# Edge-code spill to DRAM: one DMA per supertile on the scalar queue in place of four on the sync queue, with the `spilled` counts rescaled

A Trainium2 kernel in raw Bass, reviewed for correctness before it was run.

## The reference

~~~python
import numpy as np
import jax
import jax.numpy as jnp
def _softmax(x, axis=-1):
    return jax.nn.softmax(x, axis=axis)
def _gelu(x):
    return jax.nn.gelu(x, approximate=True)
def _silu(x):
    return jax.nn.silu(x)
def _sigmoid(x):
    return jax.nn.sigmoid(x)
def _layernorm(x, axis=-1, eps=1e-05):
    m = jnp.mean(x, axis=axis, keepdims=True)
    v = jnp.var(x, axis=axis, keepdims=True)
    return (x - m) / jnp.sqrt(v + eps)
def _scatter_add(tgt, idx, src, axis=0):
    return tgt.at[idx].add(src)
def _segment_sum(src, seg, n):
    return jax.ops.segment_sum(src, seg, n)
kernel_name = 'mk_adj_ffn_d1_adj_r2_529861'
def setup_inputs(seed: int=0):
    np.random.seed(seed)
    _w = jnp.asarray
    def _rec_inputs():
        import jax
        import jax.numpy as jnp
        _gk = jax.random.key(seed)
        x = -0.0005207 + 1.001 * jax.random.normal(jax.random.fold_in(_gk, 1), (4096, 128), jnp.float32)
        _a = jax.random.bernoulli(jax.random.fold_in(_gk, 2), 0.00390625, (4096, 4096))
        _a = jnp.logical_or(_a, jnp.eye(4096, dtype=bool))
        _af = _a.astype(jnp.float32)
        adj = _af
        return (x, adj)
    x, adj = _rec_inputs()
    def _L0_gnn_setup():
        import jax, jax.numpy as jnp
        import numpy as np
        N = 4096
        F = 128
        NEG_INF = -9000000000000000.0
        ALPHA = 0.2
        THRESH = 1e-06
        key = jax.random.key(seed)
        k1, k2, k3, k4 = jax.random.split(key, 4)
        x = jax.random.normal(k1, (N, F), jnp.float32)
        h0 = jax.random.normal(k2, (N, F), jnp.float32)
        limit = float(np.sqrt(6.0 / (2 * F + 1)) * 1.414)
        a = jax.random.uniform(k3, (2 * F, 1), jnp.float32, -limit, limit)
        temp = jnp.zeros((5,), jnp.float32)
        adj = jax.random.bernoulli(k4, 0.005, (N, N)).astype(jnp.float32)
        adj = jnp.maximum(adj, jnp.eye(N, dtype=jnp.float32))
        return {'x': x, 'h0': h0, 'a': a, 'temp': temp, 'adj': adj, 'l': 1}
    _L0_gnn_all = _L0_gnn_setup()
    _L0_gnn_in = {k: v for k, v in _L0_gnn_all.items() if k in ('h0', 'a', 'temp')}
    del _L0_gnn_all
    def _L0_ffn_setup():
        import jax, jax.numpy as jnp
        import numpy as np
        D_MODEL = 128
        D_STATE = 64
        D_CONV = 4
        EXPAND = 2
        HEADDIM = 64
        D_INNER = EXPAND * D_MODEL
        NHEADS = D_INNER // HEADDIM
        CONV_DIM = D_INNER + 2 * D_STATE
        D_IN_PROJ = 2 * D_INNER + 2 * D_STATE + NHEADS
        CHUNK = 128
        EPS = 1e-05
        def segsum(a):
            T = a.shape[-1]
            cs = jnp.cumsum(a, axis=-1)
            ss = cs[..., :, None] - cs[..., None, :]
            mask = jnp.tril(jnp.ones((T, T), dtype=bool))
            return jnp.where(mask, ss, -jnp.inf)
        def mamba2_block(x, W_in, conv_w, conv_b, dt_bias, A_log, D, norm_w, W_out, W_lin, b_lin):
            Bsz, L, _ = x.shape
            zxbcdt = x @ W_in
            z, xBC, dt = jnp.split(zxbcdt, [D_INNER, D_INNER + CONV_DIM], axis=-1)
            xp = jnp.pad(xBC, ((0, 0), (D_CONV - 1, 0), (0, 0)))
            conv = conv_b + sum((xp[:, k:k + L, :] * conv_w[:, k] for k in range(D_CONV)))
            xBC = jax.nn.silu(conv)
            xh, Bmat, Cmat = jnp.split(xBC, [D_INNER, D_INNER + D_STATE], axis=-1)
            dt = jax.nn.softplus(dt + dt_bias)
            A = -jnp.exp(A_log)
            nc = L // CHUNK
            xh = xh.reshape(Bsz, nc, CHUNK, NHEADS, HEADDIM)
            Bc = Bmat.reshape(Bsz, nc, CHUNK, D_STATE)
            Cc = Cmat.reshape(Bsz, nc, CHUNK, D_STATE)
            dtc = dt.reshape(Bsz, nc, CHUNK, NHEADS)
            dA = jnp.einsum('bclh,h->bhcl', dtc, A)
            A_cum = jnp.cumsum(dA, axis=-1)
            Lmat = jnp.exp(segsum(dA))
            xdt = xh * dtc[..., None]
            Y_diag = jnp.einsum('bcln,bcsn,bhcls,bcshp->bclhp', Cc, Bc, Lmat, xdt)
            decay_states = jnp.exp(A_cum[..., -1:] - A_cum)
            states = jnp.einsum('bcln,bhcl,bclhp->bchpn', Bc, decay_states, xdt)
            chunk_decay = jnp.exp(A_cum[..., -1])
            def step(h, inp):
                s, d = inp
                return (h * d[..., None, None] + s, h)
            _, prevs = jax.lax.scan(step, jnp.zeros_like(states[:, 0]), (jnp.moveaxis(states, 1, 0), jnp.moveaxis(chunk_decay, 2, 0)))
            prevs = jnp.moveaxis(prevs, 0, 1)
            Y_off = jnp.einsum('bcln,bchpn,bhcl->bclhp', Cc, prevs, jnp.exp(A_cum))
            Y = (Y_diag + Y_off + xh * D[:, None]).reshape(Bsz, L, D_INNER)
            Y = Y * jax.nn.silu(z)
            Y = Y * jax.lax.rsqrt(jnp.mean(Y * Y, axis=-1, keepdims=True) + EPS) * norm_w
            out = Y @ W_out
            return out @ W_lin + b_lin
        key = jax.random.key(seed)
        ks = jax.random.split(key, 12)
        B, L = (8, 2048)
        def gauss(k, shape, scale):
            return jax.random.normal(k, shape, dtype=jnp.float32) * scale
        return {'x': gauss(ks[0], (B, L, D_MODEL), 1.0), 'W_in': gauss(ks[1], (D_MODEL, D_IN_PROJ), D_MODEL ** (-0.5)), 'conv_w': gauss(ks[2], (CONV_DIM, D_CONV), 0.3), 'conv_b': gauss(ks[3], (CONV_DIM,), 0.1), 'dt_bias': jax.random.uniform(ks[4], (NHEADS,), minval=-4.0, maxval=-1.0), 'A_log': jnp.log(jax.random.uniform(ks[5], (NHEADS,), minval=1.0, maxval=16.0)), 'D': jnp.ones((NHEADS,), jnp.float32), 'norm_w': jnp.ones((D_INNER,), jnp.float32), 'W_out': gauss(ks[6], (D_INNER, D_MODEL), D_INNER ** (-0.5)), 'W_lin': gauss(ks[7], (D_MODEL, D_MODEL), D_MODEL ** (-0.5)), 'b_lin': jnp.zeros((D_MODEL,), jnp.float32)}
    _L0_ffn_all = _L0_ffn_setup()
    _L0_ffn_in = {k: v for k, v in _L0_ffn_all.items() if k in ('W_in', 'conv_w', 'conv_b', 'dt_bias', 'A_log', 'D', 'norm_w', 'W_out', 'W_lin', 'b_lin')}
    del _L0_ffn_all
    return {'x': x, 'adj': adj, 'L0_gnn_h0': _L0_gnn_in['h0'], 'L0_gnn_a': _L0_gnn_in['a'], 'L0_gnn_temp': _L0_gnn_in['temp'], 'L0_ffn_W_in': _L0_ffn_in['W_in'], 'L0_ffn_conv_w': _L0_ffn_in['conv_w'], 'L0_ffn_conv_b': _L0_ffn_in['conv_b'], 'L0_ffn_dt_bias': _L0_ffn_in['dt_bias'], 'L0_ffn_A_log': _L0_ffn_in['A_log'], 'L0_ffn_D': _L0_ffn_in['D'], 'L0_ffn_norm_w': _L0_ffn_in['norm_w'], 'L0_ffn_W_out': _L0_ffn_in['W_out'], 'L0_ffn_W_lin': _L0_ffn_in['W_lin'], 'L0_ffn_b_lin': _L0_ffn_in['b_lin']}
def reference(x, adj, L0_gnn_h0, L0_gnn_a, L0_gnn_temp, L0_ffn_W_in, L0_ffn_conv_w, L0_ffn_conv_b, L0_ffn_dt_bias, L0_ffn_A_log, L0_ffn_D, L0_ffn_norm_w, L0_ffn_W_out, L0_ffn_W_lin, L0_ffn_b_lin):
    import jax
    import jax.numpy as jnp
    def _L0_gnn_ref(x, h0, a, temp, adj, l):
        import jax, jax.numpy as jnp
        import numpy as np
        N = 4096
        F = 128
        NEG_INF = -9000000000000000.0
        ALPHA = 0.2
        THRESH = 1e-06
        Fdim = x.shape[1]
        feat_1 = x @ a[:Fdim]
        feat_2 = x @ a[Fdim:]
        e = jax.nn.leaky_relu(feat_1 + feat_2.T, ALPHA)
        att = jnp.where(adj > 0, e, NEG_INF)
        U = jax.nn.softmax(att, axis=1)
        P = 0.5 * U
        prop_u = U @ x
        rowsum = jnp.sum(U * P, axis=1)
        coe = jax.nn.sigmoid(temp)
        xi = x * rowsum[:, None]
        feat_odd = prop_u - xi
        feat_even = x + prop_u - xi
        feat = coe[2] * feat_odd + (1.0 - coe[2]) * feat_even
        sgn = jnp.sign(feat)
        mod = jnp.abs(feat)
        mod = jnp.where(mod > THRESH, mod - THRESH, 0.0)
        feat = mod * sgn
        pu = U @ feat
        feat_odd2 = feat - coe[3] * pu
        feat_even2 = pu + feat_odd2 * rowsum[:, None]
        feat_odd2 = coe[0] * feat_odd2 + (1.0 - coe[0]) * h0
        out = coe[1] * feat_even2 + (1.0 - coe[1]) * feat_odd2
        return out
    def _L0_ffn_ref(x, W_in, conv_w, conv_b, dt_bias, A_log, D, norm_w, W_out, W_lin, b_lin):
        import jax, jax.numpy as jnp
        import numpy as np
        D_MODEL = 128
        D_STATE = 64
        D_CONV = 4
        EXPAND = 2
        HEADDIM = 64
        D_INNER = EXPAND * D_MODEL
        NHEADS = D_INNER // HEADDIM
        CONV_DIM = D_INNER + 2 * D_STATE
        D_IN_PROJ = 2 * D_INNER + 2 * D_STATE + NHEADS
        CHUNK = 128
        EPS = 1e-05
        def segsum(a):
            T = a.shape[-1]
            cs = jnp.cumsum(a, axis=-1)
            ss = cs[..., :, None] - cs[..., None, :]
            mask = jnp.tril(jnp.ones((T, T), dtype=bool))
            return jnp.where(mask, ss, -jnp.inf)
        def mamba2_block(x, W_in, conv_w, conv_b, dt_bias, A_log, D, norm_w, W_out, W_lin, b_lin):
            Bsz, L, _ = x.shape
            zxbcdt = x @ W_in
            z, xBC, dt = jnp.split(zxbcdt, [D_INNER, D_INNER + CONV_DIM], axis=-1)
            xp = jnp.pad(xBC, ((0, 0), (D_CONV - 1, 0), (0, 0)))
            conv = conv_b + sum((xp[:, k:k + L, :] * conv_w[:, k] for k in range(D_CONV)))
            xBC = jax.nn.silu(conv)
            xh, Bmat, Cmat = jnp.split(xBC, [D_INNER, D_INNER + D_STATE], axis=-1)
            dt = jax.nn.softplus(dt + dt_bias)
            A = -jnp.exp(A_log)
            nc = L // CHUNK
            xh = xh.reshape(Bsz, nc, CHUNK, NHEADS, HEADDIM)
            Bc = Bmat.reshape(Bsz, nc, CHUNK, D_STATE)
            Cc = Cmat.reshape(Bsz, nc, CHUNK, D_STATE)
            dtc = dt.reshape(Bsz, nc, CHUNK, NHEADS)
            dA = jnp.einsum('bclh,h->bhcl', dtc, A)
            A_cum = jnp.cumsum(dA, axis=-1)
            Lmat = jnp.exp(segsum(dA))
            xdt = xh * dtc[..., None]
            Y_diag = jnp.einsum('bcln,bcsn,bhcls,bcshp->bclhp', Cc, Bc, Lmat, xdt)
            decay_states = jnp.exp(A_cum[..., -1:] - A_cum)
            states = jnp.einsum('bcln,bhcl,bclhp->bchpn', Bc, decay_states, xdt)
            chunk_decay = jnp.exp(A_cum[..., -1])
            def step(h, inp):
                s, d = inp
                return (h * d[..., None, None] + s, h)
            _, prevs = jax.lax.scan(step, jnp.zeros_like(states[:, 0]), (jnp.moveaxis(states, 1, 0), jnp.moveaxis(chunk_decay, 2, 0)))
            prevs = jnp.moveaxis(prevs, 0, 1)
            Y_off = jnp.einsum('bcln,bchpn,bhcl->bclhp', Cc, prevs, jnp.exp(A_cum))
            Y = (Y_diag + Y_off + xh * D[:, None]).reshape(Bsz, L, D_INNER)
            Y = Y * jax.nn.silu(z)
            Y = Y * jax.lax.rsqrt(jnp.mean(Y * Y, axis=-1, keepdims=True) + EPS) * norm_w
            out = Y @ W_out
            return out @ W_lin + b_lin
        return mamba2_block(x, W_in, conv_w, conv_b, dt_bias, A_log, D, norm_w, W_out, W_lin, b_lin)
    x = x + _L0_gnn_ref(_layernorm(x, axis=-1), L0_gnn_h0, L0_gnn_a, L0_gnn_temp, adj, 1)
    x = x + _L0_ffn_ref(_layernorm(x, axis=-1)[None], L0_ffn_W_in, L0_ffn_conv_w, L0_ffn_conv_b, L0_ffn_dt_bias, L0_ffn_A_log, L0_ffn_D, L0_ffn_norm_w, L0_ffn_W_out, L0_ffn_W_lin, L0_ffn_b_lin)[0]
    return x
_drawn_inputs = setup_inputs
def setup_inputs(seed=0):
    import zlib
    import numpy as np
    out = dict(_drawn_inputs(seed))
    spreads = {'L0_gnn_temp': (0.0, 0.8),
     'L0_ffn_D': (1.0, 0.2),
     'L0_ffn_norm_w': (1.0, 0.2),
     'L0_ffn_b_lin': (0.0, 0.1)}
    factors = {'L0_ffn_A_log': 7.209}
    for name, (base, spread) in spreads.items():
        noise = np.random.default_rng([zlib.crc32(name.encode()), seed]).standard_normal(out[name].shape)
        drawn = base * np.exp(spread * noise) if base else spread * noise
        out[name] = jnp.asarray(drawn.astype(out[name].dtype))
    for name, factor in factors.items():
        out[name] = (out[name] * factor).astype(out[name].dtype)
    return out
~~~

## The kernel before

This version passed the check below.

Parts that the change does not touch are left out, as marked.

~~~python
from contextlib import ExitStack
import numpy as np
import concourse.bass as bass
from concourse import mybir
F32 = mybir.dt.float32
F32R = mybir.dt.float32r
BF16 = mybir.dt.bfloat16
I8 = mybir.dt.int8
ALU = mybir.AluOpType
ACT = mybir.ActivationFunctionType
AX_X = mybir.AxisListType.X
P = 128
SHIFT = 30.0
THRESH = 1e-06
EPS = 1e-05
HUGE = 1e30
FREE = 2.0
LINK = 127.0
SLOPE = 0.2
def gnn_ffn_kernel(nc, x, adj, h0, a, temp, W_in, conv_w, conv_b, dt_bias, A_log, D, norm_w, W_out, W_lin, b_lin, out):
    N, F = x.shape
    NT = N // P
    IT = 4
    NG = NT // IT
    JB = 8
    NB = NT // JB
    BLOCKS = IT * NB
    JH = NT // BLOCKS
    XC = F + 2
    MASKS = 4
    TRB = 4
    EDGE_SLOTS = 8
    assert F == P and NG % 2 == 0
    x_v = x.rearrange("(t p) f -> p t f", p=P)
    h0_v = h0.rearrange("(t p) f -> t p f", p=P)
    out_v = out.rearrange("(t p) f -> t p f", p=P)
    xt_v = x.rearrange("(t p) f -> t p f", p=P)
    adj_v = adj.rearrange("(g i p) j -> g p i j", i=IT, p=P)
    f1_dram = nc.dram_tensor("f1_tiles", (NT, P), F32, kind="Internal").ap()
    code_dram = nc.dram_tensor("edge_codes", (NT, P, NT * P), I8, kind="Internal").ap()
    with ExitStack() as ctx:
        def sb(name, shape, dt=F32):
            return ctx.enter_context(nc.sbuf_tensor(name, shape, dt))
        def sem(name):
            return ctx.enter_context(nc.semaphore(name))
        def psum(name, shape, dt=F32):
            return ctx.enter_context(nc.psum_tensor(name, shape, dt))
        def shared(name, shape, dt, then):
            with nc.sbuf_tensor(name, shape, dt) as first:
                pass
            return first, *(sb(*t) for t in then)
        adj_in, Y2_0 = shared("adj_in", [P, 4, IT, JH * P], F32, [("Y2_0", [P, JB, 2, 2, F], F32R)])
        edges, Y2_2a = shared("edges", [P, EDGE_SLOTS, IT, P], BF16, [("Y2_2a", [P, JB, 2, F], F32R)])
        code0 = sb("code0", [P, IT, NT * P], I8)
        code1, Y2_3 = shared("code1", [P, IT, NT * P], I8, [("Y2_3", [P, JB, 2, 2, F], F32R)])
        code = [code0, code1]
        maskA = sb("maskA", [P, MASKS, JB * P], F32R)
        maskC = sb("maskC", [P, MASKS, JB * P], F32R)
        ROOM_R = 2 * 4 * P + 2 * P
# ... lines 60 to 124 left out
        DI = W_out.shape[0]
        NH = dt_bias.shape[0]
        HD = DI // NH
        DS = (conv_w.shape[0] - DI) // 2
        TAPS = conv_w.shape[1]
        CB = conv_w.shape[0] // P
        KB = DI // P
# ... lines 132 to 183 left out
        names = """x_in0 x_in1 x_in2 x_in3 small_in temp_in const_ready stats_done rstd_done norm_done norm_late dots_done xT_done xT_copied
            f1col_done sums_done negf_ready fmax_done spread_done shift_done bias_ready ycol_hi ycol_done yA_prod yA_hi yA_done yC_prod yC_hi yC_done roww_done featsum_done colw_done f1_done f1_copied f1_out f1_laid ysum_done colmean_done coef_done
            a1_ready adj_in0 adj_in1 adj_in2 adj_in3 signed tr_done coded maskA_ready maskC_ready mm_done acc_read summed
            spilled scaled_done feat_done pch vch codes_in0 codes_in1 codes_in2 codes_in3 y2_prod y2_prod_pool y2_hi y2_done
            rowx_in0 rowx_in1 base_done x1_done x1b_done stored0 stored1 w_in w_ready w_turned w_copied w_mult w_done
            ln_done rstd2 xn2_ready p_xT p_in p_cum p_g p_s p_y p_yT p_o xT_ready xl_ready in_read
# ... lines 190 to 192 left out
        S = {n: sem(n) for n in names}
        block = ctx.enter_context(nc.Block())
        R1 = NG * BLOCKS
        LEAD = 2
        SLOTS = 4
        STAGES = 5
# ... lines 199 to 204 left out
            def fixed(s_):
                slot(s_, s_ % SLOTS, s_ < NT, s_ + 1 < NT, [0 <= s_ - d < NT for d in range(1, STAGES + 1)])
            for s_ in range(2 * SLOTS):
                fixed(s_)
            with eng.Fori(0, NT // SLOTS - 3) as u:
                for k in range(SLOTS):
                    slot(u * SLOTS + (k + 2 * SLOTS), k, True, True, [True] * STAGES)
            for s_ in range(NT - SLOTS, NT):
                fixed(s_)
        LAST = NT - 1
        spare = code0[:, 0:3].rearrange("p i j -> p (i j)").bitcast(F32)
        zdt_last, ztan_last = spare[:, 0:DI + NH], spare[:, DI + NH:2 * DI + NH]
        conv_last, gate_t_last = (spare[:, 1024 + i * CB * P:1024 + (i + 1) * CB * P].rearrange("p (c w) -> p c w", c=CB) for i in range(2))
        wmix_last = spare[:, 2048:2048 + NH * P].rearrange("p (h w) -> p h w", h=NH)
        def in_banks(c):
            return (accA[0], accC[0]) if isinstance(c, int) and c >= NT - 2 else (ps[2], ps[3])
        def in_buffers(c):
            if isinstance(c, int) and c == LAST:
                return zdt_last, ztan_last, conv_last, gate_t_last
            return zdt, ztan, conv, gate_t
        def mix_of(c):
            return wmix_last if isinstance(c, int) and c == LAST else wmix
        def x_turned(c):
            return accC[1][:, 3 * P:4 * P] if isinstance(c, int) and c == LAST else ps[0][:, 0:P]
        def y_turned(c):
            if isinstance(c, int) and c >= NT - 4:
                return (ps[1] if c == LAST else accC[1])[:, 0:DI]
            return ps[3][:, 0:DI]
        def g_place(c):
            return accA[1][:, 0:P] if isinstance(c, int) and c >= NT - 3 else ps[1][:, 0:P]
        def out_place(c):
            if isinstance(c, int) and c >= NT - 4:
                return (ps[1] if c == LAST else accC[1])[:, DI:DI + F]
            return ps[1][:, P:P + F]
        XCH = 4
        TPC = NT // XCH
        def series(z):
            root = np.sqrt(z)
            return np.where(z > 1e-8, 2 * np.arctanh(root) / np.maximum(root, 1e-9), 2 + 2 * z / 3)
        top = 1.0 / 9.0
        points = top / 2 * (1 - np.cos(np.pi * (np.arange(64) + 0.5) / 64))
        log_c = [float(c) for c in np.polynomial.Polynomial.fit(points, series(points), 5, domain=[0, top]).convert().coef]
        def f1_bank(c):
            return accC[0] if c % 2 else accC[1]
        SPILL_AT = (5, 8, 11, 14)
        F1_AT = 13
        FIRST = [(0, 0), (0, 1), (0, 2), (1, 0), (1, 1), (0, 3), (1, 2), (1, 3)]
        Y2_AT = [[0, 1], [2, 3], [], [4, 5], [6, 7], [8, 9], [], [10, 11], [12, 13], [14, 15], [], [16, 17], [18, 19], [20, 21], [22], [23], [24, 25, 26, 27]]
        @block.sync
        def _(sp):
            def load_x(k):
                sp.dma_start(xn[:, k * TPC:(k + 1) * TPC, :], x_v[:, k * TPC:(k + 1) * TPC, :]).then_inc(S[f"x_in{k}"], 16)
            load_x(0)
            load_x(1)
            sp.dma_start(a2_row, a[F:2 * F].rearrange("f o -> o f").broadcast_to([P, F])).then_inc(S["small_in"], 16)
            sp.dma_start(a_col[:], a[0:F]).then_inc(S["small_in"], 16)
            load_x(2)
            load_x(3)
            def load_adj(G, h, wait=True):
                row = sp.snap(G) if not isinstance(G, int) else G
                if wait:
                    sp.wait_ge(S["signed"], G * BLOCKS + (h - 3))
                src = adj_v[bass.ds(row, 1), :, :, h * JH * P:(h + 1) * JH * P].rearrange("g p i j -> (g p) i j")
                sp.dma_start(adj_in[:, h % 4], src).then_inc(S[f"adj_in{h % 4}"], 16)
            def spill(G, par, it):
                row = sp.snap(G * IT + it) if not isinstance(G, int) else G * IT + it
                sp.wait_ge(S["coded"], (G + 1) * NT)
                sp.dma_start(code_dram[bass.ds(row, 1)].rearrange("i p j -> (i p) j"), code[par][:, it]).then_inc(S["spilled"], 16)
            for h in range(4):
                load_adj(0, h, wait=False)
            sp.dma_start(grow[:, 0:5], temp.rearrange("(o c) -> o c", o=1).broadcast_to([P, 5])).then_inc(S["temp_in"], 16)
            for h in range(4, BLOCKS):
                if h == F1_AT:
                    sp.wait_ge(S["f1_copied"], 8)
                    sp.dma_start(f1_dram.rearrange("(o t) i -> o (t i)", o=1), f1_rows[0:1, :]).then_inc(S["f1_out"], 16)
                if h == F1_AT + 1:
                    sp.wait_ge(S["f1_out"], 16)
                    sp.dma_start(f1_tiles, f1_dram).then_inc(S["f1_laid"], 16)
                load_adj(0, h)
            for h in range(BLOCKS):
                load_adj(1, h)
                if h in SPILL_AT:
                    spill(0, 0, SPILL_AT.index(h))
            with nc.sync.Fori(1, NG // 2) as u:
                for par in range(2):
                    for h in range(BLOCKS):
                        load_adj(u * 2 + par, h)
                        if h in SPILL_AT:
                            spill(u * 2 + (par - 1), 1 - par, SPILL_AT.index(h))
            def load_codes(T, k):
                row = sp.snap(T) if not isinstance(T, int) else T
                if not isinstance(T, int) or T >= SLOTS:
                    taken = sp.snap((T - SLOTS + 1) * NB + R1) if not isinstance(T, int) else (T - SLOTS + 1) * NB + R1 + (2 if T == SLOTS else 0)
                    sp.wait_ge(S["maskA_ready"], taken)
                    sp.wait_ge(S["maskC_ready"], taken)
                sp.dma_start(code0[:, k, :], code_dram[bass.ds(row, 1)].rearrange("i p j -> (i p) j")).then_inc(S[f"codes_in{k}"], 16)
            sp.wait_ge(S["spilled"], 16 * IT * (NG - 1))
            sp.wait_ge(S["maskA_ready"], R1 - BLOCKS)
            sp.wait_ge(S["maskC_ready"], R1 - BLOCKS)
            for T in range(SLOTS - 1):
                load_codes(T, T)
            for it in range(IT):
                spill(NG - 1, 1, it)
            sp.wait_ge(S["mm_done"], R1 - NB + 1)
            zw = DI + CB * P
            sp.dma_start(w_zdt[:, 0:DI], W_in[:, 0:DI]).then_inc(S["w_in"], 16)
            sp.dma_start(w_zdt[:, DI:DI + NH], W_in[:, zw:zw + NH]).then_inc(S["w_in"], 16)
            sp.dma_start(w_xbc, W_in[:, DI:zw]).then_inc(S["w_in"], 16)
            sp.dma_start(w_out, W_out.rearrange("(k p) n -> p k n", p=P)).then_inc(S["w_in"], 16)
            sp.dma_start(w_lin, W_lin).then_inc(S["w_in"], 16)
            sp.dma_start(conv_wt, conv_w.rearrange("(k p) n -> p k n", p=P)).then_inc(S["w_in"], 16)
            sp.dma_start(conv_bt, conv_b.rearrange("(k p) -> p k", p=P), allow_slow_non_contiguous=True).then_inc(S["w_in"], 16)
            sp.dma_start(normw, norm_w.rearrange("(k p) -> p k", p=P), allow_slow_non_contiguous=True).then_inc(S["w_in"], 16)
            for dst, src, n in ((b_row, b_lin, P), (dt_b, dt_bias, NH), (a_row, A_log, NH)):
                sp.dma_start(dst, src.rearrange("(o c) -> o c", o=1).broadcast_to([P, n])).then_inc(S["w_in"], 16)
            heads_of = D.rearrange("(k h) -> h k", h=P // HD)
            for h in range(P // HD):
                sp.dma_start(d_col[h * HD:(h + 1) * HD], heads_of[h:h + 1].broadcast_to([HD, KB]),
                             allow_slow_non_contiguous=True).then_inc(S["w_in"], 16)
            def load_rows(T, k):
                row = sp.snap(T) if not isinstance(T, int) else T
                wait(sp, "base_done", T - 1)
                sp.dma_start(x_in[:, k], xt_v[bass.ds(row, 1)].rearrange("i p j -> (i p) j")).then_inc(S[f"rowx_in{k}"], 16)
                sp.dma_start(h0_in[:, k], h0_v[bass.ds(row, 1)].rearrange("i p j -> (i p) j")).then_inc(S[f"rowx_in{k}"], 16)
            def store(T, k):
                row = sp.snap(T) if not isinstance(T, int) else T
                sp.wait_ge(S["out_done"], T + 1)
                sp.dma_start(out_v[bass.ds(row, 1)].rearrange("i p j -> (i p) j"), outb[:, k]).then_inc(S[f"stored{k}"], 16)
            sp.wait_ge(S["spilled"], 16 * IT * NG)
            sp.wait_ge(S["mm_done"], R1)
            load_rows(0, 0)
            def slot(s_, k, now, then, ok):
                if not isinstance(s_, int) or s_ + SLOTS - 1 < NT:
                    load_codes(s_ + (SLOTS - 1), (k + SLOTS - 1) % SLOTS)
                if then:
                    load_rows(s_ + 1, (k + 1) % 2)
                if ok[4]:
                    store(s_ - 5, (k - 1) % 2)
            schedule(nc.sync, slot)
            for c in range(NT - 5, NT):
                store(c, c % 2)
            sp.wait_ge(S["stored0"], 8 * NT)
            sp.wait_ge(S["stored1"], 8 * NT)
        @block.gpsimd
        def _(pool):
            g = nc.gpsimd
            chain = [0]
            def link(ins):
                chain[0] += 1
                ins.then_inc(S["pch"], 1)
                pool.wait_ge(S["pch"], chain[0])
            def step_to(ins):
                chain[0] += 1
                ins.then_inc(S["pch"], 1)
            def end_chain():
                g.sem_clear(S["pch"])
                chain[0] = 0
            g.memset(consts[:, 0], -0.5)
            g.memset(consts[:, 1], -1.0)
            g.memset(consts[:, 2], EPS)
            g.memset(consts[:, 3], EPS * DI)
            g.memset(ones[:], 1.0)
            g.memset(acc_s[:, :, :, F + 1:XC], 0.0)
            g.memset(ident2[:], 0.0)
            link(g.memset(ident[:], 0.0))
            g.affine_select(out=ident2[:], in_=ident2[:], compare_op=ALU.not_equal, fill=1.0, base=0,
                            pattern=[[-1, P]], channel_multiplier=1)
            g.affine_select(out=ident[:], in_=ident[:], compare_op=ALU.not_equal, fill=1.0, base=0,
                            pattern=[[-1, P]], channel_multiplier=1).then_inc(S["const_ready"], 1)
            for k in range(XCH):
                mine = slice(k * TPC, (k + 1) * TPC)
                pool.wait_ge(S["stats_done"], k + 1)
                link(g.tensor_scalar(rstd[:, mine], mv[:, mine, 1], EPS, None, ALU.add))
# ... lines 378 to 412 left out
            def features(T, k):
                row = g.snap(T) if not isinstance(T, int) else T
                n = {q: small[:, i:i + 1] for i, q in enumerate("E e r zn rho q qa rr s".split())}
                wait(pool, "summed", T + 1)
                pool.wait_ge(S["roww_done"], 2)
                link(g.tensor_copy(small[:, 0:2], roww[:, bass.ds(row, 1), :].rearrange("p a b -> p (a b)")))
                link(g.tensor_scalar(n["qa"], acc_q[:, k, 0:1], acc_q[:, k, 1:2], n["E"], ALU.add, ALU.mult))
                link(g.tensor_tensor(num[:], ps_sum[:, k, 0], ps_sum[:, k, 1], ALU.add))
# ... lines 421 to 432 left out
                link(g.tensor_tensor(scaled[:, k], featw[:, 1], n["r"].broadcast_to([P, F]), ALU.mult))
                link(g.tensor_copy(row_out[:, bass.ds(row, 1), :].rearrange("p a b -> p (a b)"), small[:, 2:6]))
                end_chain()
                g.sem_inc(S["scaled_done"], 1)
            def feature_sum(T):
                row = g.snap(T) if not isinstance(T, int) else T
                link(g.tensor_tensor(featsum[:], featsum[:], xn[:, bass.ds(row, 2), :], ALU.add))
            link(g.memset(featsum[:], 0.0))
            pool.wait_ge(S["colmean_done"], 1)
# ... lines 442 to 470 left out
            def base_of(s_, k):
                row = g.snap(s_) if not isinstance(s_, int) else s_
                kap, wz = (row_out[:, bass.ds(row, 1), i:i + 1].rearrange("p a b -> p (a b)") for i in (3, 1))
                wait(pool, f"rowx_in{k % 2}", (s_ - k % 2) * 16 + 32)
                step_to(g.tensor_tensor(featw[:, 0], xn[:, bass.ds(row, 1), :].rearrange("p a b -> p (a b)"), kap.broadcast_to([P, F]), ALU.mult))
                link(g.tensor_tensor(featw[:, 1], h0_in[:, k % 2], coef[:, 9:10].broadcast_to([P, F]), ALU.mult))
                link(g.tensor_tensor(featw[:, 0], featw[:, 0], featw[:, 1], ALU.add))
# ... lines 478 to 553 left out
        def _(dve):
# ... lines 555 to 606 left out
            def turned(jt):
                words = ps[jt // JH % TRB][:, :].bitcast(I8)
                return words.rearrange("p (i r y) -> p i r y", i=IT, y=4)[:, :, :, 2 + jt % JH]
            def codes(G, par, jt):
                n = G * NT + jt
                dve.wait_ge(S["tr_done"], n + 1)
                rows = bass.ds(v.snap(G * 512) if not isinstance(G, int) else G * 512, 512)
                v.scalar_tensor_tensor(
                    out=code[par][:, :, jt * P:(jt + 1) * P], in0=f1_rows[:, rows].rearrange("p (i r) -> p i r", i=IT),
                    scalar=neg_f2[:, jt:jt + 1], in1=turned(jt),
                    op0=ALU.is_le, op1=ALU.subtract).then_inc(S["coded"], 1)
            def mask_c(n, src, b):
                wait(dve, "mm_done", n - (MASKS - 1))
                v.tensor_scalar(maskC[:, b % MASKS], src, 1.0 - LINK, None, ALU.is_equal).then_inc(S["maskC_ready"], 1)
            def mask1(G, par, b):
                if b >= BLOCKS:
                    G, par, b = G + 1, 1 - par, b - BLOCKS
                it, ch = b // NB, b % NB
                dve.wait_ge(S["coded"], G * NT + (NT if it else (ch + 1) * JB))
                mask_c(G * BLOCKS + b, code[par][:, it, ch * JB * P:(ch + 1) * JB * P], b)
            def sum1(T, k):
                row = v.snap(T) if not isinstance(T, int) else T
                w = roww[:, bass.ds(row, 1), 1:2].rearrange("p a b -> p (a b)")
                dve.wait_ge(S["acc_read"], T + 1)
                wait(dve, "scaled_done", T - 1)
                both = accC[k][:, 0:2 * XC].rearrange("p (a b) -> p a b", a=2)
                v.scalar_tensor_tensor(out=ps_sum[:, k], in0=both, scalar=w, in1=acc_s[:, k], op0=ALU.mult, op1=ALU.add).then_inc(S["summed"], 1)
            def feat1(T, k):
                row = v.snap(T) if not isinstance(T, int) else T
                mine = xn[:, bass.ds(row, 1), :].rearrange("p a b -> p (a b)")
                wait(dve, "feat_done", T)
                dve.wait_ge(S["scaled_done"], T + 1)
                inside = chain[0] > 0
                link(v.scalar_tensor_tensor(out=fwork[:, 0], in0=mine, scalar=k_one[:, k], in1=scaled[:, k], op0=ALU.mult, op1=ALU.add))
                link(v.tensor_scalar(fwork[:, 1], fwork[:, 0], -THRESH, THRESH, ALU.max, ALU.min))
                v.tensor_tensor(mine, fwork[:, 0], fwork[:, 1], ALU.subtract).then_inc(S["feat_done"], 1)
                if inside:
                    dve.wait_ge(S["feat_done"], T + 1)
                else:
                    end_chain()
            def supertile(G, par, first=False, last=False):
                for b in range(BLOCKS):
                    it, ch = b // NB, b % NB
                    if not (last and b + LEAD >= BLOCKS):
                        mask1(G, par, b + LEAD)
                    if not last:
                        if b == 0:
                            wait(dve, "maskA_ready", G * BLOCKS)
                            wait(dve, "spilled", G * IT * 16)
                        if first and b == 0:
                            dve.wait_ge(S["f1_copied"], 8)
                            dve.wait_ge(S["yC_done"], NB)
                            dve.wait_ge(S["yA_done"], NB)
                        for j in range(JH):
                            codes(G + 1, 1 - par, b * JH + j)
                    if ch == 2 and not (first and it < 1):
                        sum1(G * IT + (it - 1), (it - 1) % 2)
                    if ch == 2 and not (first and it < 2):
                        feat1(G * IT + (it - 2), it % 2)
            chain = [0]
            def step(ins):
                chain[0] += 1
                ins.then_inc(S["vch"], 1)
                return chain[0]
            def link(ins):
                dve.wait_ge(S["vch"], step(ins))
            def end_chain():
                if chain[0]:
                    dve.wait_ge(S["vch"], chain[0])
                    v.sem_clear(S["vch"])
                chain[0] = 0
            chain[0] = NT
            end_chain()
            cols_hi = Y[:, :, :, 0, F:XC].bitcast(F32)
            cols_lo = Y[:, :, :, 1, F:XC]
            cols_w = colw[:].rearrange("p s t c -> p t s c")
            for jt in range(NT):
                if jt == 0:
                    dve.wait_ge(S["f1_copied"], 1)
                codes(0, 0, jt)
                if jt == 1:
                    biases()
                if jt == 3:
                    dve.wait_ge(S["colw_done"], 1)
                    v.tensor_tensor(colw[:, :, :, 1], colw[:, :, :, 0], colw[:, :, :, 0], ALU.mult).then_inc(S["colw_done"], 1)
                if jt == 5:
                    dve.wait_ge(S["ycol_hi"], 1)
                    v.tensor_tensor(cols_lo, cols_w, cols_hi, ALU.subtract).then_inc(S["ycol_done"], 1)
                if jt % JB == JB - 1:
                    y_low_a(jt // JB)
                    if jt // JB < LEAD:
                        mask1(0, 0, jt // JB)
            dve.wait_ge(S["sums_done"], 1)
            v.tensor_scalar(col_mean[:], accC[1][:, 0:F], 1.0 / N, None, ALU.mult).then_inc(S["colmean_done"], 1)
            supertile(0, 0, first=True)
            with v.Fori(0, NG // 2 - 1) as u:
                supertile(u * 2 + 1, 1)
                supertile(u * 2 + 2, 0)
# ... lines 705 to 713 left out
            G = NG - 1
            for b in range(BLOCKS):
# ... lines 716 to 718 left out
                else:
                    mask2(b + LEAD - BLOCKS, 0, b + LEAD - BLOCKS)
                if ch == (1 if it == IT - 1 else 2):
                    sum1(G * IT + (it - 1), (it - 1) % 2)
                if ch == 2 and it < IT - 1:
                    feat1(G * IT + (it - 2), it % 2)
                for t in Y2_AT[b]:
                    y2_low(t)
# ... lines 727 to 788 left out
            def sum_parts(c, kc):
                row = v.snap(c) if not isinstance(c, int) else c
                dve.wait_ge(S["acc_read"], c + (NT + 1))
                dve.wait_ge(S["base_done"], c + 1)
                return step(v.scalar_tensor_tensor(
                    out=part, in0=accC[kc][:, 0:2 * F].rearrange("p (a b) -> p a b", a=2),
                    scalar=roww[:, bass.ds(row, 1), 1:2].rearrange("p a b -> p (a b)"), in1=acc_s[:, kc, :, 0:F], op0=ALU.mult, op1=ALU.add))
            def join_parts(summed):
                dve.wait_ge(S["vch"], summed)
# ... lines 798 to 804 left out
            def update_x1(c, kc, joined):
                row = v.snap(c) if not isinstance(c, int) else c
                dve.wait_ge(S["vch"], joined)
                wait(dve, "x1b_done", c - 1)
                v.scalar_tensor_tensor(out=x1[:, kc], in0=part[:, 0], scalar=row_out[:, bass.ds(row, 1), 0:1].rearrange("p a b -> p (a b)"), in1=base[:, kc],
                                       op0=ALU.mult, op1=ALU.add).then_inc(S["x1_done"], 1)
            def output(c, kc, kt):
# ... lines 812 to 988 left out
        def _(act):
# ... lines 990 to 997 left out
                s.activation(pair, adj_in[:, h % 4].rearrange("p i (e w) -> p i e w", e=JH), ACT.Relu, bias=FREE, scale=HUGE).then_inc(S["signed"], 1)
            def f1_copy(c):
                act.wait_ge(S["f1_done"], c + 1)
                s.copy(f1_rows[:, c * 512:(c + 1) * 512], f1_bank(c)[:, :]).then_inc(S["f1_copied"], 1)
            def normalise(k):
                act.wait_ge(S["rstd_done"], k + 1)
                for t in range(k * TPC, (k + 1) * TPC):
                    s.activation(xn[:, t, :], xn[:, t, :], ACT.Identity, bias=shift_mean[:, t:t + 1], scale=rstd[:, t:t + 1]).then_inc(S["norm_done"], 1)
            def turned_copy(q):
                act.wait_ge(S["xT_done"], q + 1)
                s.copy(xnT[:, q * 512:(q + 1) * 512], accA[q % 2][:, :]).then_inc(S["xT_copied"], 1)
            normalise(0)
            turned_copy(0)
            normalise(1)
            turned_copy(1)
            normalise(2)
            f1_copy(0)
            sign(0, 0, first=True)
            sign(0, 1, first=True)
            for q in range(2, 5):
                turned_copy(q)
            sign(0, 2, first=True)
            turned_copy(5)
            turned_copy(6)
            sign(0, 3, first=True)
            act.wait_ge(S["bias_ready"], 1)
            s.activation(colw[:, 0, :, 0], f2col[:], ACT.Exp, bias=grow[:, 7:8])
            s.activation(colw[:, 1, :, 0], f2col[:], ACT.Exp, bias=grow[:, 5:6], scale=SLOPE).then_inc(S["colw_done"], 1)
            turned_copy(7)
            sign(0, 4)
            act.wait_ge(S["colw_done"], 2)
            s.copy(Y[:, :, :, 0, F:XC], colw[:].rearrange("p s t c -> p t s c")).then_inc(S["ycol_hi"], 1)
            def y_high_one(q, side):
                act.wait_ge(S["yC_prod" if side else "yA_prod"], q + 1)
                s.copy(Y[:, q * JB:(q + 1) * JB, side, 0, 0:F], y_first(q, side)).then_inc(S["yC_hi" if side else "yA_hi"], 1)
            def y2_high(t):
                act.wait_ge(S["feat_done" if t < NT - 2 else "last_feat"], t + 1 if t < NT - 2 else 1)
                if t == 0:
                    act.wait_ge(S["signed"], NG * BLOCKS)
                if t == JB:
                    act.wait_ge(S["coded"], NG * NT)
                if t == 2 * JB:
                    act.wait_ge(S["tr_done"], NG * NT)
                if t == 3 * JB:
                    act.wait_ge(S["spilled"], NG * IT * 16)
                if t >= 3 * JB:
                    used = R1 - BLOCKS + ((t - 3 * JB) // 2 + 1) * NB
                    act.wait_ge(S["maskA_ready"], used)
                    act.wait_ge(S["maskC_ready"], used)
                for side in range(2):
                    s.activation(y2_of(t, side)[:, 0], xn[:, t, :], ACT.Copy, scale=colw[:, side, t, 0:1]).then_inc(S["y2_hi"], 1)
            def mask_a(n, src, b):
                wait(act, "mm_done", n - (MASKS - 1))
                s.activation(maskA[:, b % MASKS], src, ACT.Relu, bias=1.0 - LINK, scale=-1.0).then_inc(S["maskA_ready"], 1)
            def mask1(G, par, b):
                if b >= BLOCKS:
                    G, par, b = G + 1, 1 - par, b - BLOCKS
                it, ch = b // NB, b % NB
                act.wait_ge(S["coded"], G * NT + (NT if it else (ch + 1) * JB))
                mask_a(G * BLOCKS + b, code[par][:, it, ch * JB * P:(ch + 1) * JB * P], b)
            def read_acc(T, k, cols, round_two=0):
                row = s.snap(T) if not isinstance(T, int) else T
                early = 2 if round_two and isinstance(T, int) and T == 0 else 0
                act.wait_ge(S["mm_done"], T * NB + (NB + early + round_two * R1))
                if round_two:
                    wait(act, "x1_done", T - 1)
                else:
                    wait(act, "scaled_done", T - 1)
                w = roww[:, bass.ds(row, 1), 0:1].rearrange("p a b -> p (a b)")
                src = accA[k][:, 0:2 * cols].rearrange("p (a b) -> p a b", a=2)
                if round_two:
                    s.mul(acc_s[:, k, :, 0:cols], src, w).then_inc(S["acc_read"], 1)
                else:
                    s.mul(acc_q[:, k], src[:, :, F + 1], w)
                    s.mul(acc_s[:, k, :, 0:F + 1], src[:, :, 0:F + 1], w).then_inc(S["acc_read"], 1)
            def supertile(G, par, first=False, last=False):
                for b in range(BLOCKS):
                    it, ch = b // NB, b % NB
                    if not last:
                        sign(G + 1, b)
                    if not (last and b + LEAD >= BLOCKS):
                        mask1(G, par, b + LEAD)
                    if ch == 1 and not (first and it == 0):
                        read_acc(G * IT + (it - 1), (it - 1) % 2, XC)
            f1_copy(1)
            f1_copy(2)
            y_high_one(0, 0)
            sign(0, 5)
            f1_copy(3)
            y_high_one(0, 1)
            f1_copy(4)
            sign(0, 6)
            f1_copy(5)
            f1_copy(6)
            sign(0, 7)
            f1_copy(7)
            y_high_one(1, 0)
            sign(0, 8)
            y_high_one(1, 1)
            mask1(0, 0, 0)
            sign(0, 9)
            act.wait_ge(S["temp_in"], 16)
            s.activation(grow[:, 0:5], grow[:, 0:5], ACT.Exp, scale=-1.0).then_inc(S["coef_done"], 1)
            sign(0, 10)
            sign(0, 11)
            y_high_one(2, 0)
            sign(0, 12)
            y_high_one(2, 1)
            mask1(0, 0, 1)
            sign(0, 13)
            sign(0, 14)
            y_high_one(3, 0)
            sign(0, 15)
            act.wait_ge(S["f1col_done"], 1)
            s.activation(hcol[:, 0], accA[1][:, 0:NT], ACT.Relu, bias=grow[:, 8:9], scale=SLOPE - 1.0)
            s.activation(hcol[:, 1], accA[1][:, 0:NT], ACT.Relu, bias=grow[:, 9:10], scale=1.0 - SLOPE).then_inc(S["roww_done"], 1)
            y_high_one(3, 1)
            act.wait_ge(S["roww_done"], 1)
            s.activation(roww[:, :, 0], hcol[:, 0], ACT.Exp, bias=-SHIFT, scale=-1.0)
            s.activation(roww[:, :, 1], hcol[:, 1], ACT.Exp, scale=-1.0).then_inc(S["roww_done"], 1)
            supertile(0, 0, first=True)
            with s.Fori(0, NG // 2 - 1) as u:
                supertile(u * 2 + 1, 1)
                supertile(u * 2 + 2, 0)
            def mask2(n, k, j):
                b = j % NB
                if isinstance(n, int) and n < 2 * NB:
# ... lines 1125 to 1130 left out
            G = NG - 1
            for b in range(BLOCKS):
# ... lines 1133 to 1135 left out
                else:
                    mask2(b + LEAD - BLOCKS, 0, b + LEAD - BLOCKS)
                if ch == (0 if it == IT - 1 else 1):
                    read_acc(G * IT + (it - 1), (it - 1) % 2, XC)
                for t in Y2_AT[b]:
                    y2_high(t)
# ... lines 1142 to 1294 left out
        def _(pe):
            t_ = nc.tensor
            def turn(G, b, first=False):
                pe.wait_ge(S["signed"], G * BLOCKS + b + 1)
                if not (first and b < TRB):
                    pe.wait_ge(S["coded"], G * NT + (b - TRB + 1) * JH)
                for it in range(IT):
                    m = t_.matmul(ps[b % TRB][:, it * P:(it + 1) * P], edges[:, b % EDGE_SLOTS, it], ident2[:], start=True, stop=True)
                m.then_inc(S["tr_done"], JH)
# ... lines 1304 to 1346 left out
            def products(n, k, b, ch, cols, y=None, between=None):
# ... lines 1348 to 1366 left out
                m.then_inc(S["mm_done"], 1)
            def supertile(G, par, first=False, last=False):
                for b in range(BLOCKS):
                    it, ch = b // NB, b % NB
# ... lines 1371 to 1376 left out
                    if ch == 0 and not (first and it < 2):
                        free_acc(G * IT + (it - 2))
                    products(G * BLOCKS + b, it % 2, b, ch, XC, 1 if first and it == 0 else None)
                    if not last:
# ... lines 1381 to 1402 left out
            supertile(0, 0, first=True)
            with t_.Fori(0, NG // 2 - 1) as u:
                supertile(u * 2 + 1, 1)
                supertile(u * 2 + 2, 0)
            supertile(NG - 1, 1, last=True)
            def turn_weights():
                pe.wait_ge(S["w_in"], 16 * 13)
# ... lines 1410 to 1578 left out
_INS = ['x', 'adj', 'L0_gnn_h0', 'L0_gnn_a', 'L0_gnn_temp', 'L0_ffn_W_in', 'L0_ffn_conv_w', 'L0_ffn_conv_b',
        'L0_ffn_dt_bias', 'L0_ffn_A_log', 'L0_ffn_D', 'L0_ffn_norm_w', 'L0_ffn_W_out', 'L0_ffn_W_lin', 'L0_ffn_b_lin']
_OUTS = [((4096, 128), 'float32')]
def kernel(**inputs):
# ... lines 1583 to 1588 left out
    for name in _INS:
        arr = _np.ascontiguousarray(inputs[name])
        arrays[f"in_{name}_dram"] = arr
        args.append(nc.dram_tensor(f"in_{name}_dram", arr.shape, _mybir.dt.from_np(arr.dtype), kind="ExternalInput").ap())
    for i, (shape, dtype) in enumerate(_OUTS):
        dt = _mybir.dt.from_np(_np.dtype(dtype))
        args.append(nc.dram_tensor(f"out_{i}_dram", shape, dt, kind="ExternalOutput").ap())
# ... lines 1596 to 1599 left out
~~~

## The change

The packed edge codes of each supertile are written to `code_dram` so that the second round can stream them back. The change replaces four row-tile DMAs on the sync queue, interleaved with the adjacency loads, by a single larger DMA per supertile. That DMA is issued from the scalar queue at block 2. The sync queue is then left to the loads, fewer fixed DMA costs are paid, and every wait on `spilled` drops from 64 counts per supertile to 16.

~~~diff
--- before.py
+++ after.py
@@ -245,9 +245,9 @@
         points = top / 2 * (1 - np.cos(np.pi * (np.arange(64) + 0.5) / 64))
         log_c = [float(c) for c in np.polynomial.Polynomial.fit(points, series(points), 5, domain=[0, top]).convert().coef]
         def f1_bank(c):
             return accC[0] if c % 2 else accC[1]
-        SPILL_AT = (5, 8, 11, 14)
+        SPILL_AT = 2
         F1_AT = 13
         FIRST = [(0, 0), (0, 1), (0, 2), (1, 0), (1, 1), (0, 3), (1, 2), (1, 3)]
         Y2_AT = [[0, 1], [2, 3], [], [4, 5], [6, 7], [8, 9], [], [10, 11], [12, 13], [14, 15], [], [16, 17], [18, 19], [20, 21], [22], [23], [24, 25, 26, 27]]
         @block.sync
@@ -265,12 +265,8 @@
                 if wait:
                     sp.wait_ge(S["signed"], G * BLOCKS + (h - 3))
                 src = adj_v[bass.ds(row, 1), :, :, h * JH * P:(h + 1) * JH * P].rearrange("g p i j -> (g p) i j")
                 sp.dma_start(adj_in[:, h % 4], src).then_inc(S[f"adj_in{h % 4}"], 16)
-            def spill(G, par, it):
-                row = sp.snap(G * IT + it) if not isinstance(G, int) else G * IT + it
-                sp.wait_ge(S["coded"], (G + 1) * NT)
-                sp.dma_start(code_dram[bass.ds(row, 1)].rearrange("i p j -> (i p) j"), code[par][:, it]).then_inc(S["spilled"], 16)
             for h in range(4):
                 load_adj(0, h, wait=False)
             sp.dma_start(grow[:, 0:5], temp.rearrange("(o c) -> o c", o=1).broadcast_to([P, 5])).then_inc(S["temp_in"], 16)
             for h in range(4, BLOCKS):
@@ -282,30 +278,24 @@
                     sp.dma_start(f1_tiles, f1_dram).then_inc(S["f1_laid"], 16)
                 load_adj(0, h)
             for h in range(BLOCKS):
                 load_adj(1, h)
-                if h in SPILL_AT:
-                    spill(0, 0, SPILL_AT.index(h))
             with nc.sync.Fori(1, NG // 2) as u:
                 for par in range(2):
                     for h in range(BLOCKS):
                         load_adj(u * 2 + par, h)
-                        if h in SPILL_AT:
-                            spill(u * 2 + (par - 1), 1 - par, SPILL_AT.index(h))
             def load_codes(T, k):
                 row = sp.snap(T) if not isinstance(T, int) else T
                 if not isinstance(T, int) or T >= SLOTS:
                     taken = sp.snap((T - SLOTS + 1) * NB + R1) if not isinstance(T, int) else (T - SLOTS + 1) * NB + R1 + (2 if T == SLOTS else 0)
                     sp.wait_ge(S["maskA_ready"], taken)
                     sp.wait_ge(S["maskC_ready"], taken)
                 sp.dma_start(code0[:, k, :], code_dram[bass.ds(row, 1)].rearrange("i p j -> (i p) j")).then_inc(S[f"codes_in{k}"], 16)
-            sp.wait_ge(S["spilled"], 16 * IT * (NG - 1))
+            sp.wait_ge(S["spilled"], 16 * (NG - 1))
             sp.wait_ge(S["maskA_ready"], R1 - BLOCKS)
             sp.wait_ge(S["maskC_ready"], R1 - BLOCKS)
             for T in range(SLOTS - 1):
                 load_codes(T, T)
-            for it in range(IT):
-                spill(NG - 1, 1, it)
             sp.wait_ge(S["mm_done"], R1 - NB + 1)
             zw = DI + CB * P
             sp.dma_start(w_zdt[:, 0:DI], W_in[:, 0:DI]).then_inc(S["w_in"], 16)
             sp.dma_start(w_zdt[:, DI:DI + NH], W_in[:, zw:zw + NH]).then_inc(S["w_in"], 16)
@@ -329,9 +319,9 @@
             def store(T, k):
                 row = sp.snap(T) if not isinstance(T, int) else T
                 sp.wait_ge(S["out_done"], T + 1)
                 sp.dma_start(out_v[bass.ds(row, 1)].rearrange("i p j -> (i p) j"), outb[:, k]).then_inc(S[f"stored{k}"], 16)
-            sp.wait_ge(S["spilled"], 16 * IT * NG)
+            sp.wait_ge(S["spilled"], 16 * NG)
             sp.wait_ge(S["mm_done"], R1)
             load_rows(0, 0)
             def slot(s_, k, now, then, ok):
                 if not isinstance(s_, int) or s_ + SLOTS - 1 < NT:
@@ -651,9 +641,9 @@
                         mask1(G, par, b + LEAD)
                     if not last:
                         if b == 0:
                             wait(dve, "maskA_ready", G * BLOCKS)
-                            wait(dve, "spilled", G * IT * 16)
+                            wait(dve, "spilled", G * 16)
                         if first and b == 0:
                             dve.wait_ge(S["f1_copied"], 8)
                             dve.wait_ge(S["yC_done"], NB)
                             dve.wait_ge(S["yA_done"], NB)
@@ -1038,9 +1028,9 @@
                     act.wait_ge(S["coded"], NG * NT)
                 if t == 2 * JB:
                     act.wait_ge(S["tr_done"], NG * NT)
                 if t == 3 * JB:
-                    act.wait_ge(S["spilled"], NG * IT * 16)
+                    act.wait_ge(S["spilled"], NG * 16)
                 if t >= 3 * JB:
                     used = R1 - BLOCKS + ((t - 3 * JB) // 2 + 1) * NB
                     act.wait_ge(S["maskA_ready"], used)
                     act.wait_ge(S["maskC_ready"], used)
@@ -1069,15 +1059,21 @@
                     s.mul(acc_s[:, k, :, 0:cols], src, w).then_inc(S["acc_read"], 1)
                 else:
                     s.mul(acc_q[:, k], src[:, :, F + 1], w)
                     s.mul(acc_s[:, k, :, 0:F + 1], src[:, :, 0:F + 1], w).then_inc(S["acc_read"], 1)
+            def spill(G, par):
+                row = s.snap(G * IT) if not isinstance(G, int) else G * IT
+                act.wait_ge(S["coded"], (G + 1) * NT)
+                s.dma_start(code_dram[bass.ds(row, IT)].rearrange("i p j -> p i j"), code[par][:]).then_inc(S["spilled"], 16)
             def supertile(G, par, first=False, last=False):
                 for b in range(BLOCKS):
                     it, ch = b // NB, b % NB
                     if not last:
                         sign(G + 1, b)
                     if not (last and b + LEAD >= BLOCKS):
                         mask1(G, par, b + LEAD)
+                    if b == SPILL_AT:
+                        spill(G, par)
                     if ch == 1 and not (first and it == 0):
                         read_acc(G * IT + (it - 1), (it - 1) % 2, XC)
             f1_copy(1)
             f1_copy(2)
~~~

## The check

The check is the build for the chip, then a run in the instruction-level simulator with its race detector on. The run must end, and the outputs must be finite and agree with the reference within bounds. The ways it can end:

A. it passes
B. a data race: two accesses to the same memory (SBUF, PSUM or DRAM) that nothing orders, a PSUM bank conflict among them
C. a semaphore race: a wait that different increments can meet, or an increment or clear that is not ordered with a wait and can change what the wait sees
D. deadlock or hang: instructions wait on each other for ever, whether the build finds the cycle, the simulator stops, or the run times out
E. NaN or inf turns up in an output or on the way
F. wrong values: finite, but they differ from the reference by more than the check allows
G. a read of memory that was never written or still holds another tile's data, or an access out of bounds
H. the build refuses the kernel: no space, an operand or instruction that the hardware rules do not allow, or a check of the builder such as low-precision accumulation
I. the chip stops the program with an error

## The review, before the run

Sizes: N = 4096, so NT = 32, IT = 4, NG = 8, JB = 8, NB = 4, BLOCKS = 16, R1 = 128.

**Count of `spilled`, the greatest risk.** The old sync program spilled G = 0 before its loop and G = 0..6 in all once the loop ended. It then spilled the last supertile with `for it in range(IT): spill(NG - 1, 1, it)`. The change deletes that tail.

The only new call is `if b == SPILL_AT: spill(G, par)` inside the scalar engine's `supertile`. That function is called as follows:
- `supertile(0, 0, first=True)` gives G = 0.
- `s.Fori(0, NG // 2 - 1)` makes 3 trips of `u * 2 + 1` and `u * 2 + 2`, which gives G = 1..6.

That makes 7 calls. The last supertile does not go through `supertile` on this engine. It is written out as `G = NG - 1` / `for b in range(BLOCKS):`, with `mask2`, `read_acc` and `y2_high`.

No diff hunk touches that loop, and its omitted lines are unchanged. They cannot call a scalar-engine `spill` that did not exist before. The `last` flag in `supertile` suggests G = 7 is covered, but only the tensor engine is shown calling `supertile(NG - 1, 1, last=True)`.

So `spilled` ends at 7 × 16 = 112. The waits against it are:
- Sync, `16 * (NG - 1)` = 112: met, so the first three `load_codes` go out.
- Vector, `wait(dve, "spilled", G * 16)`: at most 96 for G = 6, met.
- Sync, `sp.wait_ge(S["spilled"], 16 * NG)` = 128: never met.
- Scalar, `y2_high` at `t == 3 * JB`, `NG * 16` = 128: never met.

Sync stops before `load_rows(0, 0)`, so there are no row inputs, no further code loads and no stores. Scalar stops at tile 24, so the `y2_hi` increments for tiles 24 to 31 never come. No other visible instruction raises `spilled`. Without those two waits, round two would read rows 28 to 31 of `code_dram`, which were never written.

**Earlier deadlock.** The new `act.wait_ge(S["coded"], (G + 1) * NT)` follows `mask1(G, par, 4)` at b = 2. There it = 1, so `mask1` already waits for `G * NT + NT`. The spill adds no blocking. For G = 0, all of `sign(0, 0..15)` precede it. Safe.

**Code buffer reuse.** The vector engine writes `code[par]`, and the `coded` wait orders the spill after it. The vector engine overwrites that buffer with the codes of G + 2 during supertile G + 1, after waiting for (G + 1) × 16, which covers spills 0..G. Safe by count.

**Two spills in flight on one semaphore.** Spill G can be issued before the vector engine's wait for G × 16 passes. The Trainium skill's page "DMA: Bandwidth & Descriptors" warns that early engine completions of a later DMA can fill such a count. The old version shared `spilled` among overlapping DMAs on one queue in the same way and passed. A small doubt remains.

**Reload of code0.** The first `load_codes` wait for 112 and for both mask counts at R1 − BLOCKS = 112. Spill 6 and round-one reads of `code0` are then finished. Safe.

**Shapes and build.** `code_dram[bass.ds(row, IT)].rearrange("i p j -> p i j")` is [128, 4, 4096] int8, equal to `code[par][:]`. Partitions are outermost and runs are 4096 contiguous bytes, so there are few descriptors. The same skill page lists the scalar queue as a plain-copy DMA issuer. `s.snap(G * IT)` follows the existing register pattern. Safe.

**Adjacency loads.** They keep their `signed` waits and lose only the spill stalls. Safe.

**Numerics.** No arithmetic or dtype changes.

The place that deserves the least trust is the written-out last supertile on the scalar engine: it has no spill, while the totals still expect NG of them.

Chances: A 3%, B 2%, C 2%, D 90%, E 0.5%, F 0.5%, G 1%, H 0.5%, I 0.5%.

Forecast: D

## The result

The version failed with a semaphore race.

~~~text
SemaphoreRace: Activation (I-5032) increments semaphore 152:spilled from 16 to 32 and is not ordered after DVE (I-10841)'s wait for it >= 16, which can be met by Activation (I-4857) (incremented it to 16) and also by this update: on hardware the wait may pass after either.
~~~

## The repair

A later version passed the same check. Against the failing version:

~~~diff
--- before.py
+++ after.py
@@ -1054,31 +1054,31 @@
                 else:
                     wait(act, "scaled_done", T - 1)
                 w = roww[:, bass.ds(row, 1), 0:1].rearrange("p a b -> p (a b)")
                 src = accA[k][:, 0:2 * cols].rearrange("p (a b) -> p a b", a=2)
                 if round_two:
                     s.mul(acc_s[:, k, :, 0:cols], src, w).then_inc(S["acc_read"], 1)
                 else:
                     s.mul(acc_q[:, k], src[:, :, F + 1], w)
                     s.mul(acc_s[:, k, :, 0:F + 1], src[:, :, 0:F + 1], w).then_inc(S["acc_read"], 1)
-            def spill(G, par):
+            def spill(G, par, last):
                 row = s.snap(G * IT) if not isinstance(G, int) else G * IT
-                act.wait_ge(S["coded"], (G + 1) * NT)
+                act.wait_ge(S["coded"], (G + 1) * NT + (0 if last else 1))
                 s.dma_start(code_dram[bass.ds(row, IT)].rearrange("i p j -> p i j"), code[par][:]).then_inc(S["spilled"], 16)
             def supertile(G, par, first=False, last=False):
                 for b in range(BLOCKS):
                     it, ch = b // NB, b % NB
                     if not last:
                         sign(G + 1, b)
                     if not (last and b + LEAD >= BLOCKS):
                         mask1(G, par, b + LEAD)
                     if b == SPILL_AT:
-                        spill(G, par)
+                        spill(G, par, last)
                     if ch == 1 and not (first and it == 0):
                         read_acc(G * IT + (it - 1), (it - 1) % 2, XC)
             f1_copy(1)
             f1_copy(2)
             y_high_one(0, 0)
             sign(0, 5)
             f1_copy(3)
             y_high_one(0, 1)
             f1_copy(4)
@@ -1127,18 +1127,20 @@
             G = NG - 1
             for b in range(BLOCKS):
                 it, ch = b // NB, b % NB
                 if b + LEAD < BLOCKS:
                     mask1(G, 1, b + LEAD)
                 else:
                     mask2(b + LEAD - BLOCKS, 0, b + LEAD - BLOCKS)
                 if ch == (0 if it == IT - 1 else 1):
                     read_acc(G * IT + (it - 1), (it - 1) % 2, XC)
+                if b == BLOCKS - LEAD:
+                    spill(G, 1, True)
                 for t in Y2_AT[b]:
                     y2_high(t)
             mask2(2, 0, 2)
             for t in Y2_AT[BLOCKS][:-2]:
                 y2_high(t)
             read_acc(NT - 1, 1, XC)
             for t in Y2_AT[BLOCKS][-2:]:
                 y2_high(t)
             mask2(3, 0, 3)
~~~

## Which parts matter

Each of these was run through the same check:

- the repair without its part at lines 1136 to 1136 (from `for t in Y2_AT[b]:`) of the failing version: deadlocked ("DeadlockException: Deadlock detected! / simulate(): machine quiescent with 14 timeline(s) still parked — deadlock: /   core 0 I-3005: parked on SemWait { wait: SyncWait { sync_type: semaphore, id: 163, ant_name: Some("y2_hi"), wait_mode: sem_ge_imm, wait_value: Some(49), wait_reg: None }, receive_overhead_ns: 7 }")

## Why

**The fault.** Spills `G` and `G + 1` share `spilled`, and nothing makes the second wait until the vector engine has consumed the first one's count.

The lines are `act.wait_ge(S["coded"], (G + 1) * NT)` and the DMA after it in the scalar engine's `spill`, against `wait(dve, "spilled", G * 16)` in the vector engine's `supertile`.

**The arithmetic.** Each spill adds 16.
- The first increment, 0 to 16, is `spill(0, 0)`, called from `supertile(0, 0, first=True)`. In the message this is I-4857.
- The second, 16 to 32, is the call with G = 1, in the first trip of `s.Fori` (`u * 2 + 1`, u = 0). This is I-5032.
- A vector wait for 16 means `G * 16` with G = 1, so it stands at b = 0 of the vector engine's supertile 1. It is the only vector wait on `spilled` among the printed lines.

Spill 1 needs `coded` >= 64. The vector engine supplies the 64th increment with the last `codes(1, ...)` of supertile 0. It then enters supertile 1, runs `mask1`, waits for `maskA_ready`, and only then reaches its wait on `spilled`.

Once `coded` is 64 the scalar engine may therefore issue spill 1 while the vector engine still stands before that wait. `mask1(G, par, 4)` at b = 2 already asks for the same 64, so it adds no order. The wait for 16 can then be met by either spill, which is what the tool reports.

**The cure.** The repair waits for `(G + 1) * NT + (0 if last else 1)`. For G = 1 that is 65. The 65th increment comes from `codes(2, 0)`, which the vector engine runs after its wait for 16. Spill 1 now starts only after that wait has passed, and the same holds for G = 2 to 6. This is a real ordering and not a silenced check.

The partial run supports it. With the explicit last spill left out, this part was still in, and the run got past the race and ended in a deadlock.

**The other part of the repair.** The added `spill(G, 1, True)` has nothing to do with the race. It cures a second fault in the failing version.

The scalar engine writes its last supertile out separately, so `spill` is called only for G = 0 to 6 and `spilled` could reach no more than 112. `y2_high(24)` waits for `NG * 16` = 128. Tiles 0 to 23 give 48 increments of `y2_hi`, and the partial run parks an instruction on `y2_hi` >= 49.

In scalar code order the added spill, at b = 14, stands before `y2_high(24)`, which comes from `Y2_AT[BLOCKS]` after the loop. Without that spill the scalar engine waits at tile 24 for a count that nothing raises. The parked instruction waits in turn for the scalar engine.

The offset is 0 for the last spill because `coded` ends at 256 and 257 would never come. The `last` argument passed inside `supertile` is always False on this engine, so it only carries the offset.

**Not settled.**
- b = 14 is the first block that calls `mask2`, so that spill may also be ordered behind sync's wait for 112 through the loaded codes. Most of the body of `mask2` is left out. An earlier place was not run.
- The old spills stood behind `load_adj`'s `signed` waits on sync. The new spill stands behind `sign(G + 1, 2)` in scalar program order, which is past the `signed` count that the first old spill of a supertile waited for, so those waits alone do not explain why the old version passed. What ordered the old spills cannot be read off, since part of `sign` is left out.
- The added last spill without the `+ 1` in the other spills was not run.

## On a chip

The race could do harm where a spill is still unfinished when the next one starts, spill 0 and spill 1 for example. Apart from the race, the missing eighth spill would leave the waits for 128 unmet. The Trainium skill's page "DMA: Bandwidth & Descriptors" says that two DMAs in flight on one semaphore can fill a count before the earlier one has finished. The vector engine could then write `codes(2, ...)` into `code0` while spill 0 still reads it, and wrong codes could go to `code_dram`; this rests on that page and the code, since no chip run is shown.

## The review in hindsight

The review stated the race and then gave it little weight. It wrote "Spill G can be issued before the vector engine's wait for G × 16 passes", then answered it with "The old version shared `spilled` among overlapping DMAs on one queue in the same way and passed." That sameness was not checked. The old spills followed `load_adj` and its `signed` waits on sync, while the new ones stand behind `sign`, `mask1` and a `coded` wait on another engine.

Its own remark "The spill adds no blocking" was the clue. A wait already met at `coded` = 64 cannot order spill 1 after a vector wait that comes later than the 64th increment. C got 2%.

The missing eighth spill was a real fault. The partial run parks on `y2_hi` >= 49, just after tile 23, as the count of 112 against 128 foretold. But the race comes at the second spill, long before the last supertile, so forecast D named the second failure and not the first.

## What to carry to other kernels

When a DMA moves to another engine's queue, list every wait on its semaphore again. For each later increment whose DMA can be in flight together with one that the earlier wait counts, find the line that orders it after that wait. A guard that can be met before the waiter reaches its wait does not order the later increment after that wait; look for a count that the waiter itself raises after its wait, and check that nothing else can raise it. Also count the calls in loop bodies written out separately for the last trip: here the run with the race part but without the last spill deadlocked.
